# A change to a kernel

A Trainium2 kernel in raw Bass. Each change is traced through the code before it is run; then its result is given, and at the end why.

## The inputs

The reference program's inputs, by name, type and shape:

~~~text
x: float32 [64, 32, 512]
cond_128: float32 [64, 128]
fside_S_0: float32 [32]
L0_cond_W0: float32 [128, 128]
L0_cond_b0: float32 [128]
L0_cond_W1: float32 [128, 128]
L0_cond_b1: float32 [128]
L0_cond_W2: float32 [128, 8]
L0_cond_b2: float32 [8]
L0_cond_weight: float32 [8, 32, 32, 1]
L0_cond_bias_k: float32 [8, 32]
L0_attn_Wq: float32 [512, 512]
L0_attn_Wkv: float32 [512, 32]
L0_attn_Wo: float32 [512, 512]
L0_cond2_weight: float32 [32, 8, 9]
L0_cond2_c_weight: float32 [32, 128]
L0_ffn_W_org: float32 [512, 512]
L0_ffn_lora_down: float32 [8, 512, 64]
L0_ffn_lora_up: float32 [8, 64, 512]
L0_ffn_lora_keys: float32 [8, 128]
L0_ffn_Wq: float32 [128, 512]
~~~

## The kernel

This version passes the check below. Parts that the changes do not touch are left out, as marked.

~~~python
import concourse.bass as bass
from concourse import mybir
from contextlib import ExitStack
F32 = mybir.dt.float32
F32R = mybir.dt.float32r
ALU = mybir.AluOpType
ACT = mybir.ActivationFunctionType
AX = mybir.AxisListType
P = 128
BATCH, SEQ, DIM = 64, 32, 512
TOK = BATCH * SEQ
GROUPS = 8
GT = TOK // GROUPS
GB = GT // SEQ
NQ = GT // P
PH = DIM // P
HEADS, HD = 32, 16
HC = P // HD
PAIRS = GB // 2
EXPERTS, RANK = 8, 64
MIX = 8
HI, LO = 0, 1
START = dict(sel=128, qmask=16, condT=64, w0=128, w1=128, w2=8, b0=1, b1=1, b2=8, bank_bias=128, bank_w=256, kdiag=8,
             cwT=128, fside=1)
KEEP = dict(alibi=256, kvscale=1, quad=4, lane=4, even=1, odd=1, keysT=8, wq2=512, ones=128, ident=128)
def columns(pack):
    at, out = 0, {}
    for name, n in pack.items():
        out[name] = (at, at + n)
        at += n
    return out, at
START_AT, START_N = columns(START)
KEEP_AT, KEEP_N = columns(KEEP)
WEIGHTS = ["wq", "wo", "wd", "worg", "wu"]
def build(nc, x_d, start_d, keep_d, kvc_d, w_d, swap_d, out_d):
    ctx = ExitStack()
    with ctx:
        def sb(name, shape, dt=F32):
            return ctx.enter_context(nc.sbuf_tensor(name, shape, dt))
        def sem(name):
            return ctx.enter_context(nc.semaphore(name))
        W = {n: sb(n, [P, 2, PH, DIM], F32R) for n in WEIGHTS}
        wkv = sb("wkv", [P, 2, PH, 4, 2 * HD], F32R)
        wconv = sb("wconv", [P, 2, 3, P], F32R)
        keep = sb("keep", [P, KEEP_N])
# ... lines 46 to 48 left out
        kdiag = sb("kdiag", [P, 2, HC, GT], F32R)
        vdiag = sb("vdiag", [P, 2, GB, 2, 4, HD], F32R)
        probsT = sb("probsT", [P, 2, GB, HC, SEQ], F32R)
        xphase = sb("xphase", [P, 2, GB, P + 2], F32R)
        staging = sb("staging", [P, 3, DIM])
        xin = sb("xin", [P, NQ * DIM])
        x1 = sb("x1", [P, NQ, DIM])
        tmp = sb("tmp", [P, 2, DIM])
        soft = sb("soft", [P, 5, DIM])
        aggb = sb("aggb", [P, TOK])
        ctxb = sb("ctxb", [P, BATCH])
        mixd = sb("mixd", [P, 2, NQ, 4, SEQ], F32R)
        mix_att = sb("mix_att", [P, BATCH // 4, MIX])
        mix_a = sb("mix_a", [P, NQ, SEQ])
        mix_hl = sb("mix_hl", [P, 2, NQ, SEQ], F32R)
        smx = sb("smx", [P, PAIRS, 2 * HC])
        ssum = sb("ssum", [P, PAIRS, 2 * HC])
        srec = sb("srec", [P, PAIRS, 2 * HC])
        ysum = sb("ysum", [P, PH, GB])
        co = sb("co", [P, 4, GB * EXPERTS])
        comx = sb("comx", [P, 3, GB])
        coef = sb("coef", [P, 2, EXPERTS // 2, GB])
        attd = sb("attd", [P, BATCH // 4])
        mixs = sb("mixs", [P, 24])
        keep_bank = sb("keep_bank", [P, SEQ * MIX])
        hmlp = aggb[:, 0:2 * BATCH].rearrange("p (a b) -> p a b", a=2)
        diag_att = aggb[:, DIM:DIM + BATCH // 4 * MIX]
        start = soft[:, 3:5, :].rearrange("p a b -> p (a b)")
        def st(name):
            a, b = START_AT[name]
            return start[:, a:b]
        def kp(name):
            a, b = KEEP_AT[name]
            return keep[:, a:b]
        def q_half(s, k):
            return q_x[:, s, :].rearrange("p (b c s) -> p b c s", b=GB, c=PH)[:, :, 2 * k:2 * k + 2, :]
        def av_part(half, q):
            return avbank[q][0:64].rearrange("p a (b h s) -> p (a b) h s", b=2, h=HC)[:, :, 4 * half:4 * half + 4]
        def o_of(b):
            return q_x[:].rearrange("p s (c n) -> p s c n", c=PH) if is_last(b) else o_h
        def x1_of(b):
            return staging if is_last(b) else x1
        def attn_row(b, q):
            return sc[q] if is_last(b) else row[q]
        def is_last(b):
            return isinstance(b, int) and b == GROUPS - 1
        def o_part(b, s, half, q):
            return o_of(b)[64 * half:64 * half + 64, s, :, q * P:(q + 1) * P].rearrange("p h (s b) -> p b h s", b=4)
        def yt_view(q):
            return ytbank[q].rearrange("p (b t o) -> p b t o", b=4, t=PH)
        def y_part(s, q):
            return c1_y[:, s, :, q * P:(q + 1) * P].rearrange("p t (o b) -> p b t o", b=4)
        ones = kp("ones")
        kvt = tmp[:, 0, 0:GT]
        kv_hl = soft[:, 3, :].bitcast(F32R).rearrange("p (s n) -> p s n", s=2)
        vnat = tmp[:, 1, :]
        kv_in = tmp[:, 0, 0:128].rearrange("p (t n) -> p t n", t=PH)
        def pb(name, banks=1):
            return ctx.enter_context(nc.psum_tensor(name, [P, banks, DIM], F32))
        feat, score, aux = pb("feat", 2), pb("score", 2), pb("aux", 2)
        rows = [pb(f"rows{q}") for q in range(NQ)]
        feat, sc = [feat[:, k, :] for k in range(2)], [score[:, k, :] for k in range(2)]
        row = [r[:, 0, :] for r in rows]
        small = aux[:, 1, :]
        ybank = [aux[:, 0, :], feat[0]]
        ytbank = [feat[1], aux[:, 0, :]]
        avbank = [score, aux]
        start_in, keep_in, kvc_in = sem("start_in"), sem("keep_in"), sem("kvc_in")
        stage_in = [sem(f"stage_in{u}") for u in range(7)]
        x_in, x1_in = sem("x_in"), [sem(f"x1_in{q}") for q in range(NQ)]
        k_spread = sem("k_spread")
        xph_in = [sem(f"xph_in{q}") for q in range(NQ)]
        out_done = [sem(f"out_done{q}") for q in range(NQ)]
        zeroed, wu_lo = sem("zeroed"), sem("wu_lo")
        w_hi, w_lo, kvc_hi, kvc_lo = sem("w_hi"), sem("w_lo"), sem("kvc_hi"), sem("kvc_lo")
        mlp_mm, mlp_act, mixs_dve, mixs_exp, bank_kept = (sem("mlp_mm"), sem("mlp_act"), sem("mixs_dve"),
                                                          sem("mixs_exp"), sem("bank_kept"))
        ctx_mm, ctx_done = sem("ctx_mm"), sem("ctx_done")
        agg_outer, agg_mm, agg_done = sem("agg_outer"), sem("agg_mm"), sem("agg_done")
        mix_prod, mix_red, mix_split, mix_ready = (sem("mix_prod"), sem("mix_red"), sem("mix_split"),
                                                   sem("mix_ready"))
        x_hi, x_lo = sem("x_hi"), sem("x_lo")
        c1_mm, c1_t, c1_hi, c1_lo = sem("c1_mm"), sem("c1_t"), sem("c1_hi"), sem("c1_lo")
        kv_mm, kv_t, kv_hi, kv_lo, v_tr, v_ready = (sem("kv_mm"), sem("kv_t"), sem("kv_hi"), sem("kv_lo"),
                                                    sem("v_tr"), sem("v_ready"))
        q_mm, q_hi, q_lo = sem("q_mm"), sem("q_hi"), sem("q_lo")
        s_mm, s_bias, s_max, s_sub, s_exp, s_sum, s_rec, s_norm, s_tr, p_hi, p_lo01, p_lo23 = (
            sem("s_mm"), sem("s_bias"), sem("s_max"), sem("s_sub"), sem("s_exp"), sem("s_sum"),
            sem("s_rec"), sem("s_norm"), sem("s_tr"), sem("p_hi"), sem("p_lo01"), sem("p_lo23"))
        av_mm, o_hi, o_lo = sem("av_mm"), sem("o_hi"), sem("o_lo")
        wo_mm, x1_add = sem("wo_mm"), sem("x1_add")
        xph_hi, xph_lo = sem("xph_hi"), sem("xph_lo")
        y_mm, y_t, yt_mm, y_sum, y_hi, y_lo = sem("y_mm"), sem("y_t"), sem("yt_mm"), sem("y_sum"), sem("y_hi"), sem("y_lo")
        co_mm, co_dve, co_exp = sem("co_mm"), sem("co_dve"), sem("co_exp")
        h_mm, h_t, h_hi, h_lo = sem("h_mm"), sem("h_t"), sem("h_hi"), sem("h_lo")
        out_mm, out_add = sem("out_mm"), sem("out_add")
        swap_out = [sem(f"swap_out{q}") for q in range(NQ)]
        swap_rows = [swap_d[q].rearrange("t i m j -> (i m) t j") for q in range(NQ)]
        swap_cols = [swap_d[q].rearrange("t i m j -> (t i) (m j)") for q in range(NQ)]
        x_g = x_d.rearrange("(g q p) c -> p g q c", q=NQ, p=P)
        out_g = out_d.rearrange("(g q p) c -> p g q c", q=NQ, p=P)
        NW = len(WEIGHTS) * PH
        SLOT = [n % 5 for n in range(NW)]
        SLOT[17:20] = [5, 6, 2]
        X1_FREE = 15
        LAST_LO = 17
        def stage(n):
            u = SLOT[n]
            return staging[:, u, :] if u < 3 else x1[:, u - 3, :] if u < 5 else tmp[:, u - 5, :]
        def uses(n):
            before = [m for m in range(n) if SLOT[m] == SLOT[n]]
            return len(before) + 1, (before[-1] if before else None)
        NB4 = BATCH // 4
        CO = 9
        block = ctx.enter_context(nc.Block())
        @block.sync
        def _(sp):
            sp.dma_start(start[:, 0:START_N], start_d).then_inc(start_in, 16)
            def load_weight(n):
                before = uses(n)[1]
                if before is not None:
                    sp.wait_ge(w_hi, before + 1)
                    sp.wait_ge(w_lo, before + 1)
                name, c = WEIGHTS[n // PH], n % PH
                sp.dma_start(stage(n), w_d[name][:, c * DIM:(c + 1) * DIM]).then_inc(stage_in[SLOT[n]], 16)
            def spread_k(g, heads):
                sp.wait_ge(kv_hi, g + 1)
                sp.wait_ge(kv_lo, g + 1)
                for h in heads:
                    src = 32 * (h % 4)
                    sp.dma_start(kdiag[HD * h:HD * (h + 1), :, h, :].bitcast(F32),
                                 kv_hl[src:src + HD, :, :].bitcast(F32)).then_inc(k_spread, 16)
            def load_x(g):
                sp.dma_start(xin[:].rearrange("p (q c) -> p q c", q=NQ),
                             x_g[:, bass.ds(g, 1)].squeeze(1)).then_inc(x_in, 16)
            def load_x1(g, q):
                sp.dma_start(x1_of(g)[:, q, :], x_g[:, bass.ds(g, 1), q].squeeze(1)).then_inc(x1_in[q], 16)
            def by_phase(b, g=None):
                for q in range(NQ):
                    sp.wait_ge(x1_add, NQ * b + q + 1)
                    sp.dma_start(swap_rows[q], x1_of(b)[:, q, :].rearrange("p (t j) -> p t j", t=PH)).then_inc(swap_out[q], 16)
                for q in range(NQ):
                    sp.wait_ge(swap_out[q], 16 * (b + 1))
                    sp.dma_start(xin[:, q * DIM:(q + 1) * DIM], swap_cols[q]).then_inc(xph_in[q], 16)
                if g is not None:
                    spread_k(g, range(HC))
            def store(b, last):
                for q in range(NQ):
                    sp.wait_ge(out_add, NQ * b + q + 1)
                    sp.dma_start(out_g[:, bass.ds(b, 1), q].squeeze(1), x1_of(b)[:, q, :]).then_inc(out_done[q], 16)
                for q in range(NQ):
                    sp.wait_ge(out_done[q], 16 * (b + 1))
                    if not last:
                        load_x1(b + 1, q)
            for n in range(14):
                load_weight(n)
            sp.wait_ge(zeroed, 3)
            spread_k(0, range(HC))
            sp.wait_ge(x_hi, 1)
# ... lines 208 to 218 left out
            with sp.Fori(1, GROUPS - 1) as g:
                by_phase(g - 1, g)
                sp.wait_ge(xph_hi, NQ * g)
                sp.wait_ge(xph_lo, NQ * g)
                load_x(g + 1)
                store(g - 1, False)
            by_phase(GROUPS - 2, GROUPS - 1)
            sp.wait_ge(mix_red, GROUPS)
            for q in range(NQ):
                load_x1(GROUPS - 1, q)
            sp.wait_ge(xph_hi, NQ * (GROUPS - 1))
            sp.wait_ge(xph_lo, NQ * (GROUPS - 1))
            by_phase(GROUPS - 1)
            store(GROUPS - 2, True)
            store(GROUPS - 1, True)
        @block.tensor
        def _(pe):
            def split_mm(out, a_hi, a_lo, b_hi, b_lo, first, last):
                pe.matmul(out, a_hi, b_hi, start=first, stop=False)
                pe.matmul(out, a_hi, b_lo, start=False, stop=False)
                return pe.matmul(out, a_lo, b_hi, start=False, stop=last)
            pe.wait_ge(start_in, 16)
            pe.matmul(small[:, 0:BATCH], st("w0"), st("condT"), start=True, stop=True).then_inc(mlp_mm, 1)
            pe.matmul(sc[0][:, 0:BATCH], st("cwT"), st("condT"), start=True, stop=True).then_inc(ctx_mm, 1)
            pe.wait_ge(mlp_act, 1)
            pe.matmul(small[:, 0:BATCH], st("w1"), hmlp[:, 0, :], start=True, stop=True).then_inc(mlp_mm, 1)
            pe.wait_ge(mlp_act, 2)
            pe.matmul(small[0:BATCH, 0:MIX], hmlp[:, 1, :], st("w2"), start=True, stop=True).then_inc(mlp_mm, 1)
            pe.wait_ge(mixs_dve, 7)
            pe.matmul(small[:, 0:NB4 * MIX], st("sel")[0:BATCH, :], diag_att[0:BATCH, :],
                      start=True, stop=True).then_inc(mlp_mm, 1)
            def agg_part(c):
                pe.wait_ge(agg_outer, c + 1)
                if c == 0:
                    pe.wait_ge(keep_in, 16)
                    pe.wait_ge(ctx_done, 1)
                if c >= 2:
                    pe.wait_ge(agg_done, c - 1)
                pe.matmul(sc[c % 2], ones, aggb[:, c * DIM:(c + 1) * DIM], start=True, stop=True).then_inc(agg_mm, 1)
            def mix(g):
                pe.wait_ge(x_hi, g + 1)
                pe.wait_ge(x_lo, NQ * (g + 1))
                pe.wait_ge(mix_ready, g + 1)
                for k in range(2):
                    for t in range(2 * k, 2 * k + 2):
                        for q in range(NQ):
                            at = (t % 2) * GT + q * P
                            xs = [q_x[:, s, q * DIM + t * P:q * DIM + (t + 1) * P] for s in (HI, LO)]
                            ms = [mixd[:, s, q].rearrange("p a b -> p (a b)") for s in (HI, LO)]
                            mm = split_mm(feat[k][:, at:at + P], xs[HI], xs[LO], ms[HI], ms[LO], True, True)
                    mm.then_inc(c1_mm, 1)
            def kv_and_q(g):
                pe.wait_ge(kvc_hi, 1)
                pe.wait_ge(kvc_lo, 1)
                for t in range(PH):
                    if t % 2 == 0:
                        pe.wait_ge(c1_hi, 2 * g + t // 2 + 1)
                        pe.wait_ge(c1_lo, 2 * g + t // 2 + 1)
                    ws = [wkv[:, s, t].rearrange("p r n -> p (r n)") for s in (HI, LO)]
                    mm = split_mm(small[:, 0:GT], ws[HI], ws[LO], c1_y[:, HI, t, :], c1_y[:, LO, t, :],
                                  t == 0, t == PH - 1)
                mm.then_inc(kv_mm, 1)
                pe.wait_ge(w_hi, PH)
                pe.wait_ge(w_lo, PH)
                for c in range(PH):
                    for t in range(PH):
                        ws = [W["wq"][:, s, t, c * P:(c + 1) * P] for s in (HI, LO)]
                        at = (c % 2) * GT
                        mm = split_mm(feat[c // 2][:, at:at + GT], ws[HI], ws[LO],
                                      c1_y[:, HI, t, :], c1_y[:, LO, t, :], t == 0, t == PH - 1)
                    if c % 2:
                        mm.then_inc(q_mm, 1)
            def scores(g, p):
                if p == 0:
                    pe.wait_ge(q_hi, 2 * (g + 1))
                    pe.wait_ge(q_lo, 2 * (g + 1))
                    pe.wait_ge(k_spread, 16 * HC * (g + 1))
                if p >= 2:
                    pe.wait_ge(s_bias, PAIRS * g + p - 1)
                for b in (2 * p, 2 * p + 1):
                    qs = [q_x[:, s, b * P:(b + 1) * P] for s in (HI, LO)]
                    ks = [kdiag[:, s, :, b * SEQ:(b + 1) * SEQ] for s in (HI, LO)]
                    at = (b % 2) * GT
                    mm = split_mm(sc[p % 2][:, at:at + GT], qs[HI], qs[LO], ks[HI], ks[LO], True, True)
                mm.then_inc(s_mm, 1)
            def attend(b, q):
                pe.wait_ge(v_ready, b + 1)
                pe.wait_ge(p_hi, PAIRS * b + 2 * q + 2)
                pe.wait_ge(p_lo01 if q == 0 else p_lo23, 2 * (b + 1))
                for m in range(4):
                    n = 4 * q + m
                    vs = [vdiag[:, s, n].rearrange("p z c d -> p (z c d)") for s in (HI, LO)]
                    ps = [probsT[:, s, n].rearrange("p a b -> p (a b)") for s in (HI, LO)]
                    mm = split_mm(avbank[q][:, m // 2, m % 2 * GT:(m % 2 + 1) * GT],
                                  vs[HI], vs[LO], ps[HI], ps[LO], True, True)
                mm.then_inc(av_mm, 1)
            def out_proj(b):
                pe.wait_ge(w_hi, 2 * PH)
                pe.wait_ge(w_lo, 2 * PH)
                for q in range(NQ):
                    pe.wait_ge(o_hi, 2 * (NQ * b + q + 1))
                    pe.wait_ge(o_lo, 2 * (NQ * b + q + 1))
                    for c in range(PH):
                        os = [o_of(b)[:, s, c, q * P:(q + 1) * P] for s in (HI, LO)]
                        mm = split_mm(attn_row(b, q), os[HI], os[LO], W["wo"][:, HI, c, :], W["wo"][:, LO, c, :],
                                      c == 0, c == PH - 1)
                    mm.then_inc(wo_mm, 1)
            def conv(b, with_front):
                for q in range(NQ):
                    pe.wait_ge(xph_hi, NQ * b + q + 1)
                    pe.wait_ge(xph_lo, NQ * b + q + 1)
                    if q == 1 and with_front:
                        pe.wait_ge(q_hi, 2 * (b + 1) + 1)
                        pe.wait_ge(q_lo, 2 * (b + 1) + 1)
                    for k in range(3):
                        xs = [xphase[:, s, 4 * q:4 * q + 4, k:k + P] for s in (HI, LO)]
                        mm = split_mm(ybank[q], wconv[:, HI, k, :], wconv[:, LO, k, :], xs[HI], xs[LO],
                                      k == 0, k == 2)
                    mm.then_inc(y_mm, 1)
            def transpose_y(b, q, with_front):
                pe.wait_ge(y_t, NQ * b + q + 1)
                if q == 0 and with_front:
                    pe.wait_ge(q_lo, 2 * (b + 1) + 2)
                for m in range(4):
                    mm = pe.transpose(ytbank[q][:, m * P:(m + 1) * P], tmp[:, q, m * P:(m + 1) * P], kp("ident"))
                mm.then_inc(yt_mm, 1)
            def coef_query(b):
                pe.wait_ge(y_sum, NQ * (b + 1))
                for t in range(PH):
                    mm = pe.matmul(small[:, 0:GB], kp("wq2")[:, t * P:(t + 1) * P], ysum[:, t, :],
                                   start=(t == 0), stop=(t == PH - 1))
                mm.then_inc(co_mm, 1)
            def coef_scores(b):
                pe.wait_ge(co_dve, CO * b + 2)
                pe.matmul(small[:, 64:64 + GB * EXPERTS], ones, co[:, 1, :], start=True, stop=True)\
                  .then_inc(co_mm, 1)
            def lora_down(b, k):
                pe.wait_ge(w_hi, 3 * PH)
                pe.wait_ge(w_lo, 3 * PH)
                pe.wait_ge(y_hi, NQ * (b + 1))
                pe.wait_ge(y_lo, NQ * (b + 1))
                for e in (2 * k, 2 * k + 1):
                    for t in range(PH):
                        ws = [W["wd"][:, s, t, e * P:(e + 1) * P] for s in (HI, LO)]
                        at = (e % 2) * GT
                        mm = split_mm(feat[k][:, at:at + GT], ws[HI], ws[LO],
                                      c1_y[:, HI, t, :], c1_y[:, LO, t, :], t == 0, t == PH - 1)
                mm.then_inc(h_mm, 1)
            def base(b, q):
                if q == 0:
                    pe.wait_ge(w_hi, 4 * PH)
                    pe.wait_ge(w_lo, 4 * PH)
                pe.wait_ge(y_hi, NQ * b + q + 1)
                pe.wait_ge(y_lo, NQ * b + q + 1)
                if is_last(b):
                    pe.wait_ge(out_add, NQ * b)
                for t in range(PH):
                    ys = [c1_y[:, s, t, q * P:(q + 1) * P] for s in (HI, LO)]
                    split_mm(row[q], ys[HI], ys[LO], W["worg"][:, HI, t, :], W["worg"][:, LO, t, :],
                             t == 0, False)
            def lora_up(b):
                pe.wait_ge(w_hi, NW)
                pe.wait_ge(w_lo, LAST_LO)
                pe.wait_ge(wu_lo, NW - LAST_LO)
                for k in range(2):
                    pe.wait_ge(h_hi, 2 * b + k + 1)
                    pe.wait_ge(h_lo, 2 * b + k + 1)
                    for q in range(NQ):
                        for e in (2 * k, 2 * k + 1):
                            hs = [o_h[:, s, e, q * P:(q + 1) * P] for s in (HI, LO)]
                            mm = split_mm(row[q], hs[HI], hs[LO], W["wu"][:, HI, e, :], W["wu"][:, LO, e, :],
                                          False, e == PH - 1)
                        if k == 1:
                            mm.then_inc(out_mm, 1)
            agg_part(0)
            mix(0)
            kv_and_q(0)
            for c in range(1, 4):
                agg_part(c)
            pe.wait_ge(zeroed, 3)
            pe.wait_ge(agg_done, 4)
            for p in range(PAIRS):
                scores(0, p)
            def front_and_back(g):
                b = g - 1
                attend(b, 0)
                mix(g)
                attend(b, 1)
                out_proj(b)
                kv_and_q(g)
                conv(b, True)
                transpose_y(b, 0, True)
                scores(g, 0)
                transpose_y(b, 1, True)
                scores(g, 1)
                base(b, 0)
                scores(g, 2)
                scores(g, 3)
                coef_query(b)
                base(b, 1)
                coef_scores(b)
                lora_down(b, 0)
                lora_down(b, 1)
            with pe.Fori(1, GROUPS - 1) as g:
                front_and_back(g)
                lora_up(g - 1)
            front_and_back(GROUPS - 1)
            b = GROUPS - 1
            attend(b, 0)
            attend(b, 1)
            out_proj(b)
            lora_up(b - 1)
            conv(b, False)
            transpose_y(b, 0, False)
            transpose_y(b, 1, False)
            base(b, 0)
            coef_query(b)
            base(b, 1)
            coef_scores(b)
            lora_down(b, 0)
            lora_down(b, 1)
            lora_up(b)
        @block.scalar
        def _(act):
            def copy(out, in_):
                return act.activation(out, in_, ACT.Copy)
            act.dma_start(xin[:].rearrange("p (q c) -> p q c", q=NQ), x_g[:, 0]).then_inc(x_in, 16)
            act.dma_start(tmp[:, 0, :], kvc_d).then_inc(kvc_in, 16)
            act.dma_start(keep[:], keep_d).then_inc(keep_in, 16)
            def split_weight(n):
                act.wait_ge(stage_in[SLOT[n]], 16 * uses(n)[0])
                copy(W[WEIGHTS[n // PH]][:, HI, n % PH, :], stage(n)).then_inc(w_hi, 1)
            def x_split(g):
                act.wait_ge(x_in, 16 * (g + 1))
                copy(q_x[:, HI, :], xin[:]).then_inc(x_hi, 1)
            def aggb_copy(c):
                act.wait_ge(agg_mm, c + 1)
                copy(aggb[:, c * DIM:(c + 1) * DIM], sc[c % 2]).then_inc(agg_done, 1)
            def c1_split(g):
                for k in range(2):
                    act.wait_ge(c1_t, 2 * g + k + 1)
                    copy(c1_y[:, HI, 2 * k:2 * k + 2, :].rearrange("p a b -> p (a b)"),
                         tmp[:, k, :]).then_inc(c1_hi, 1)
            def kv_split(g):
                act.wait_ge(kv_t, g + 1)
                copy(kv_hl[:, HI, :], kvt).then_inc(kv_hi, 1)
            def q_split(g, k):
                act.wait_ge(q_mm, 2 * g + k + 1)
                copy(q_half(HI, k), feat[k].rearrange("p (c b s) -> p b c s", c=2, b=GB)).then_inc(q_hi, 1)
            def exp(g, p):
                act.wait_ge(s_sub, PAIRS * g + p + 1)
                act.activation(soft[:, p % 3, :], soft[:, p % 3, :], ACT.Exp).then_inc(s_exp, 1)
            def probs_split(g, p):
                act.wait_ge(s_tr, PAIRS * g + p + 1)
                copy(probsT[:, HI, 2 * p:2 * p + 2].rearrange("p a b c -> p (a b c)"),
                     soft[:, 3 + p % 2, :]).then_inc(p_hi, 1)
            def o_split(b, q):
                act.wait_ge(av_mm, NQ * b + q + 1)
                for half in range(2):
                    copy(o_part(b, HI, half, q), av_part(half, q)).then_inc(o_hi, 1)
            def xph_split(b, q):
                act.wait_ge(xph_in[q], 16 * (b + 1))
                copy(xphase[:, HI, 4 * q:4 * q + 4, 1:P + 1],
                     xin[:, q * DIM:(q + 1) * DIM].rearrange("p (b j) -> p b j", b=4)).then_inc(xph_hi, 1)
            def y_split(b, q):
                act.wait_ge(yt_mm, NQ * b + q + 1)
                copy(y_part(HI, q), yt_view(q)).then_inc(y_hi, 1)
            def coef_exp(b):
                act.wait_ge(co_dve, CO * b + 4)
                act.activation(co[:, 3, :], co[:, 2, :], ACT.Exp,
                               scale=1.0 / (SEQ * 128.0 ** 0.5)).then_inc(co_exp, 1)
            def h_split(b, k):
                act.wait_ge(h_t, 2 * b + k + 1)
                copy(o_h[:, HI, 2 * k:2 * k + 2, :].rearrange("p a b -> p (a b)"),
                     tmp[:, k, :]).then_inc(h_hi, 1)
# ... lines 494 to 519 left out
            act.wait_ge(mlp_mm, 1)
            act.activation(hmlp[:, 0, :], small[:, 0:BATCH], ACT.Gelu, bias=st("b0")).then_inc(mlp_act, 1)
            act.wait_ge(kvc_in, 16)
            copy(wkv[:, HI], kv_in.unsqueeze(2).to_broadcast((P, PH, 4, 2 * HD)))
            copy(wconv[:, HI].rearrange("p a b -> p (a b)"), tmp[:, 0, 128:512]).then_inc(kvc_hi, 1)
            act.wait_ge(mlp_mm, 2)
            act.activation(hmlp[:, 1, :], small[:, 0:BATCH], ACT.Gelu, bias=st("b1")).then_inc(mlp_act, 1)
            split_weight(0)
            split_weight(1)
# ... lines 529 to 578 left out
        def _(pool):
            def lo_of(out, whole, hi):
                return pool.tensor_tensor(out, whole, hi.bitcast(F32), ALU.subtract)
            pool.memset(kdiag[:].bitcast(F32).rearrange("p a b c -> p (a b c)"), 0.0).then_inc(zeroed, 1)
            pool.memset(vdiag[:].bitcast(F32).rearrange("p s b z c d -> p (s b z c d)"), 0.0).then_inc(zeroed, 1)
            pool.memset(xphase[:, :, :, 0:P + 2:P + 1].bitcast(F32), 0.0).then_inc(zeroed, 1)
            def split_weight(n):
                pool.wait_ge(w_hi, n + 1)
                pool.wait_ge(w_lo, n)
                w = W[WEIGHTS[n // PH]]
                lo_of(w[:, LO, n % PH, :], stage(n), w[:, HI, n % PH, :]).then_inc(w_lo, 1)
            def x_split(g, q):
                pool.wait_ge(x_hi, g + 1)
                sl = slice(q * DIM, (q + 1) * DIM)
                lo_of(q_x[:, LO, sl], xin[:, sl], q_x[:, HI, sl]).then_inc(x_lo, 1)
            def mix_product(g, products):
                for q in range(NQ):
                    last = pool.tensor_tensor(
                        products[:, q * 256:(q + 1) * 256].rearrange("p (o k) -> p o k", k=MIX),
                        mix_att[:, bass.ds(NQ * g + q, 1), :].to_broadcast((P, SEQ, MIX)),
                        keep_bank[:].rearrange("p (o k) -> p o k", k=MIX), ALU.mult)
                last.then_inc(mix_prod, 1)
            def mix_diag(g):
                pool.wait_ge(mix_split, 2 * (g + 1))
                pool.tensor_tensor(
                    mixd[:].rearrange("p s q m o -> p (s q) m o"),
                    mix_hl[:].bitcast(F32).rearrange("p s q o -> p (s q) o").unsqueeze(2)
                    .to_broadcast((P, 2 * NQ, 4, SEQ)),
                    kp("lane").unsqueeze(1).unsqueeze(3).to_broadcast((P, 2 * NQ, 4, SEQ)),
                    ALU.mult).then_inc(mix_ready, 1)
            def c1_split(g):
                for k in range(2):
                    pool.wait_ge(c1_hi, 2 * g + k + 1)
                    sl = [c1_y[:, s, 2 * k:2 * k + 2, :].rearrange("p a b -> p (a b)") for s in (HI, LO)]
                    lo_of(sl[LO], tmp[:, k, :], sl[HI]).then_inc(c1_lo, 1)
            def v_spread(g):
                pool.wait_ge(zeroed, 3)
                pool.wait_ge(v_tr, g + 1)
                pool.tensor_tensor(
                    vdiag[:, :, :, 0].rearrange("p s b c d -> p (s b) c d"),
                    vnat.rearrange("p (n e) -> p n e", e=2 * HD)[:, :, HD:2 * HD].unsqueeze(2)
                    .to_broadcast((P, 2 * GB, 4, HD)),
                    kp("quad").unsqueeze(1).unsqueeze(3).to_broadcast((P, 2 * GB, 4, HD)),
                    ALU.mult).then_inc(v_ready, 1)
            def heads(ap):
                return ap.rearrange("p (h k) -> p h k", k=SEQ)
            def s_subtract(g, p):
                pool.wait_ge(s_max, PAIRS * g + p + 1)
                s = heads(soft[:, p % 3, :])
                pool.tensor_tensor(s, s, smx[:, p, :].unsqueeze(2).to_broadcast((P, 2 * HC, SEQ)),
                                   ALU.subtract).then_inc(s_sub, 1)
            def probs_rest(g, p):
                pool.wait_ge(p_hi, PAIRS * g + p + 1)
                sl = [probsT[:, s, 2 * p:2 * p + 2].rearrange("p a b c -> p (a b c)") for s in (HI, LO)]
                lo_of(sl[LO], soft[:, 3 + p % 2, :], sl[HI]).then_inc(p_lo01, 1)
            def s_normalize(g, p):
                pool.wait_ge(s_rec, PAIRS * g + p + 1)
                s = heads(soft[:, p % 3, :])
                pool.tensor_tensor(s, s, srec[:, p, :].unsqueeze(2).to_broadcast((P, 2 * HC, SEQ)),
                                   ALU.mult).then_inc(s_norm, 1)
            pool.wait_ge(kvc_hi, 1)
            lo_of(wkv[:, LO], kv_in.unsqueeze(2).to_broadcast((P, PH, 4, 2 * HD)), wkv[:, HI])
# ... lines 641 to 645 left out
            for c in range(4):
                pool.tensor_tensor(
                    aggb[:, c * DIM:(c + 1) * DIM].rearrange("p (q n) -> p q n", q=4),
                    attd[:, 4 * c:4 * c + 4].unsqueeze(2).to_broadcast((P, 4, P)),
                    st("bank_bias").unsqueeze(1).to_broadcast((P, 4, P)), ALU.mult).then_inc(agg_outer, 1)
                if c == 0:
                    pool.wait_ge(keep_in, 16)
# ... lines 653 to 699 left out
        def _(dve):
            add, sub, mult = ALU.add, ALU.subtract, ALU.mult
            def heads(ap):
                return ap.rearrange("p (h k) -> p h k", k=SEQ)
            def split_weight(n, done=w_lo):
                dve.wait_ge(w_hi, n + 1)
                w = W[WEIGHTS[n // PH]]
                dve.tensor_tensor(w[:, LO, n % PH, :], stage(n), w[:, HI, n % PH, :].bitcast(F32), sub)\
                   .then_inc(done, 1)
            dve.wait_ge(start_in, 16)
            dve.tensor_copy(keep_bank[:], st("bank_w")).then_inc(bank_kept, 1)
            dve.wait_ge(ctx_mm, 1)
            dve.tensor_scalar(ctxb[:], sc[0][:, 0:BATCH], st("fside"), None, add).then_inc(ctx_done, 1)
            split_weight(0)
            split_weight(1)
            lg, B = mixs[0:BATCH], BATCH
            dve.wait_ge(mlp_mm, 3)
            dve.tensor_tensor(lg[:, 0:MIX], small[0:B, 0:MIX], st("b2")[0:B, :], add).then_inc(mixs_dve, 1)
            dve.wait_ge(mixs_dve, 1)
            dve.tensor_reduce(lg[:, 16:17], lg[:, 0:MIX], AX.X, ALU.max).then_inc(mixs_dve, 1)
            dve.wait_ge(mixs_dve, 2)
            dve.tensor_scalar(lg[:, 0:MIX], lg[:, 0:MIX], lg[:, 16:17], None, sub).then_inc(mixs_dve, 1)
            dve.wait_ge(mixs_exp, 1)
            dve.tensor_reduce(lg[:, 17:18], lg[:, 8:8 + MIX], AX.X, add).then_inc(mixs_dve, 1)
            dve.wait_ge(mixs_dve, 4)
            dve.reciprocal(lg[:, 18:19], lg[:, 17:18]).then_inc(mixs_dve, 1)
            dve.wait_ge(mixs_dve, 5)
            dve.tensor_scalar(lg[:, 0:MIX], lg[:, 8:8 + MIX], lg[:, 18:19], None, mult).then_inc(mixs_dve, 1)
            dve.wait_ge(mixs_dve, 6)
            dve.tensor_tensor(diag_att[0:B, :].rearrange("p (q k) -> p q k", k=MIX),
# ... lines 730 to 748 left out
            dve.tensor_tensor(diag_att.rearrange("p (q k) -> p q k", k=MIX), mix_att[:],
                              st("kdiag").unsqueeze(1).to_broadcast((P, NB4, MIX)), mult).then_inc(mixs_dve, 1)
            dve.wait_ge(mixs_dve, 9)
            dve.tensor_reduce(attd[:], diag_att.rearrange("p (q k) -> p q k", k=MIX), AX.X, add)\
# ... lines 753 to 762 left out
            def c1_bias(g, first):
                for k in range(2):
                    if first:
                        dve.wait_ge(agg_done, 1)
                    dve.wait_ge(c1_mm, 2 * g + k + 1)
                    dve.tensor_tensor(tmp[:, k, :].rearrange("p (t n) -> p t n", t=2),
                                      feat[k].rearrange("p (t n) -> p t n", t=2),
                                      aggb[:, bass.ds(g * GT, GT)].unsqueeze(1).to_broadcast((P, 2, GT)), add)\
                       .then_inc(c1_t, 1)
            def kv(g):
                dve.wait_ge(kv_mm, g + 1)
                dve.tensor_scalar(kvt, small[:, 0:GT], kp("kvscale"), None, mult).then_inc(kv_t, 1)
                dve.wait_ge(kv_hi, g + 1)
                dve.tensor_tensor(kv_hl[:, LO, :], kvt, kv_hl[:, HI, :].bitcast(F32), sub).then_inc(kv_lo, 1)
                dve.wait_ge(kv_lo, g + 1)
                dve.transpose(vnat, kv_hl.bitcast(F32).rearrange("p s n -> p (s n)")).then_inc(v_tr, 1)
            def q_rest(g, k):
                dve.wait_ge(q_hi, 2 * g + k + 1)
                dve.tensor_tensor(q_half(LO, k), feat[k].rearrange("p (c b s) -> p b c s", c=2, b=GB),
                                  q_half(HI, k).bitcast(F32), sub).then_inc(q_lo, 1)
            def xph_rest(b, q):
                dve.wait_ge(xph_hi, NQ * b + q + 1)
                dve.tensor_tensor(xphase[:, LO, 4 * q:4 * q + 4, 1:P + 1],
                                  xin[:, q * DIM:(q + 1) * DIM].rearrange("p (b j) -> p b j", b=4),
                                  xphase[:, HI, 4 * q:4 * q + 4, 1:P + 1].bitcast(F32), sub).then_inc(xph_lo, 1)
            def h_rest(b, k):
                dve.wait_ge(h_hi, 2 * b + k + 1)
                sl = [o_h[:, s, 2 * k:2 * k + 2, :].rearrange("p a b -> p (a b)") for s in (HI, LO)]
                dve.tensor_tensor(sl[LO], tmp[:, k, :], sl[HI].bitcast(F32), sub).then_inc(h_lo, 1)
            def s_shifted(g, p, first):
                n = PAIRS * g + p
                dve.wait_ge(s_mm, n + 1)
                if p == 3:
                    dve.wait_ge(s_tr, n - 2)
                elif not first:
                    dve.wait_ge(s_tr, PAIRS * g)
                s = soft[:, p % 3, :]
                dve.tensor_tensor(s.rearrange("p (b n) -> p b n", b=2), sc[p % 2].rearrange("p (b n) -> p b n", b=2),
                                  kp("alibi").unsqueeze(1).to_broadcast((P, 2, GT)), add).then_inc(s_bias, 1)
            def s_maximum(g, p):
                dve.wait_ge(s_bias, PAIRS * g + p + 1)
                dve.tensor_reduce(smx[:, p, :], heads(soft[:, p % 3, :]), AX.X, ALU.max).then_inc(s_max, 1)
            def s_biased(g, p, first):
                s_shifted(g, p, first)
                s_maximum(g, p)
            def s_total(g, p):
                n = PAIRS * g + p
                dve.wait_ge(s_exp, n + 1)
                dve.tensor_reduce(ssum[:, p, :], heads(soft[:, p % 3, :]), AX.X, add).then_inc(s_sum, 1)
                dve.wait_ge(s_sum, n + 1)
                dve.reciprocal(srec[:, p, :], ssum[:, p, :]).then_inc(s_rec, 1)
            def s_transpose(g, p, first):
                n = PAIRS * g + p
                dve.wait_ge(s_norm, n + 1)
                if p < 2:
                    if not first:
                        dve.wait_ge(p_lo23, 2 * g + p - 1)
                else:
                    dve.wait_ge(p_lo01, 2 * g + p - 1)
                dve.transpose(soft[:, 3 + p % 2, :], soft[:, p % 3, :]).then_inc(s_tr, 1)
            def probs_rest(g, p):
                dve.wait_ge(p_hi, PAIRS * g + p + 1)
                sl = [probsT[:, s, 2 * p:2 * p + 2].rearrange("p a b c -> p (a b c)") for s in (HI, LO)]
                dve.tensor_tensor(sl[LO], soft[:, 3 + p % 2, :], sl[HI].bitcast(F32), sub)\
                   .then_inc(p_lo01 if p < 2 else p_lo23, 1)
            def o_rest(b, q):
                dve.wait_ge(o_hi, 2 * (NQ * b + q + 1))
                for half in range(2):
                    dve.tensor_tensor(o_part(b, LO, half, q), av_part(half, q),
                                      o_part(b, HI, half, q).bitcast(F32), sub).then_inc(o_lo, 1)
            def attn_residual(b, q):
                dve.wait_ge(x1_in[q], 16 * (b + 1))
                dve.wait_ge(wo_mm, NQ * b + q + 1)
                dve.tensor_tensor(x1_of(b)[:, q, :], attn_row(b, q), x1_of(b)[:, q, :], add).then_inc(x1_add, 1)
            def y_context(b, with_front):
                for q in range(NQ):
# ... lines 839 to 843 left out
                        dve.wait_ge(h_lo, 2 * b)
                    dve.tensor_tensor(
                        tmp[:, q, :].rearrange("p (b j) -> p b j", b=4), ybank[q].rearrange("p (b j) -> p b j", b=4),
                        ctxb[:, bass.ds(b * GB + 4 * q, 4)].unsqueeze(2).to_broadcast((P, 4, P)), add)\
                       .then_inc(y_t, 1)
            def y_rest(b, q):
                dve.wait_ge(yt_mm, NQ * b + q + 1)
                dve.wait_ge(y_hi, NQ * b + q + 1)
                dve.tensor_tensor(y_part(LO, q), yt_view(q), y_part(HI, q).bitcast(F32), sub).then_inc(y_lo, 1)
            def y_total(b):
                for q in range(NQ):
                    dve.tensor_reduce(ysum[:, :, 4 * q:4 * q + 4],
                                      ytbank[q].rearrange("p (b t o) -> p t b o", b=4, t=PH), AX.X, add)\
                       .then_inc(y_sum, 1)
            def coef_1(b):
                dve.wait_ge(co_mm, 2 * b + 1)
                dve.tensor_copy(co[:, 0, 0:GB], small[:, 0:GB]).then_inc(co_dve, 1)
                dve.wait_ge(co_dve, CO * b + 1)
                dve.tensor_tensor(co[:, 1, :].rearrange("p (b e) -> p b e", e=EXPERTS),
                                  co[:, 0, 0:GB].unsqueeze(2).to_broadcast((P, GB, EXPERTS)),
                                  kp("keysT").unsqueeze(1).to_broadcast((P, GB, EXPERTS)), mult)\
                   .then_inc(co_dve, 1)
            def coef_2(b):
                lg = small[:, 64:64 + GB * EXPERTS].rearrange("p (b e) -> p b e", e=EXPERTS)
                ex = co[:, 3, :].rearrange("p (b e) -> p b e", e=EXPERTS)
                dve.wait_ge(co_mm, 2 * b + 2)
                dve.tensor_reduce(comx[:, 0, :], lg, AX.X, ALU.max).then_inc(co_dve, 1)
                dve.wait_ge(co_dve, CO * b + 3)
                dve.tensor_tensor(co[:, 2, :].rearrange("p (b e) -> p b e", e=EXPERTS), lg,
                                  comx[:, 0, :].unsqueeze(2).to_broadcast((P, GB, EXPERTS)), sub)\
                   .then_inc(co_dve, 1)
                return ex
            def coef_3(b):
                ex = co[:, 3, :].rearrange("p (b e) -> p b e", e=EXPERTS)
                dve.wait_ge(co_exp, b + 1)
                dve.tensor_reduce(comx[:, 1, :], ex, AX.X, add).then_inc(co_dve, 1)
                dve.wait_ge(co_dve, CO * b + 5)
                dve.reciprocal(comx[:, 2, :], comx[:, 1, :]).then_inc(co_dve, 1)
                dve.wait_ge(co_dve, CO * b + 6)
                dve.tensor_tensor(ex, ex, comx[:, 2, :].unsqueeze(2).to_broadcast((P, GB, EXPERTS)), mult)\
                   .then_inc(co_dve, 1)
                dve.wait_ge(co_dve, CO * b + 7)
                pairs = co[:, 3, :].rearrange("p (b c e) -> p c b e", c=EXPERTS // 2, e=2)
                dve.tensor_scalar(coef[:, 0], pairs[:, :, :, 0], kp("even"), None, mult).then_inc(co_dve, 1)
                dve.wait_ge(co_dve, CO * b + 8)
                dve.scalar_tensor_tensor(out=coef[:, 1], in0=pairs[:, :, :, 1], scalar=kp("odd"),
                                         in1=coef[:, 0], op0=mult, op1=add).then_inc(co_dve, 1)
            def hidden(b, k):
                dve.wait_ge(h_mm, 2 * b + k + 1)
                dve.wait_ge(co_dve, CO * (b + 1))
                dve.wait_ge(yt_mm, NQ * b + k + 1)
                dve.tensor_tensor(
                    tmp[:, k, :].rearrange("p (e s b) -> p e s b", s=SEQ, b=4),
                    feat[k].rearrange("p (e s b) -> p e s b", s=SEQ, b=4),
                    coef[:, 1, 2 * k:2 * k + 2, :].rearrange("p e (q b) -> p (e q) b", b=4).unsqueeze(2)
                    .to_broadcast((P, 2 * NQ, SEQ, 4)), mult)\
                   .then_inc(h_t, 1)
            def out_residual(b, q):
                dve.wait_ge(out_mm, NQ * b + q + 1)
                dve.wait_ge(xph_in[q], 16 * (b + 1))
                dve.tensor_tensor(x1_of(b)[:, q, :], row[q], x1_of(b)[:, q, :], add).then_inc(out_add, 1)
            c1_bias(0, True)
            for k in range(2):
                dve.wait_ge(c1_hi, k + 1)
                sl = [c1_y[:, s, 2 * k:2 * k + 2, :].rearrange("p a b -> p (a b)") for s in (HI, LO)]
                dve.tensor_tensor(sl[LO], tmp[:, k, :], sl[HI].bitcast(F32), sub).then_inc(c1_lo, 1)
            for n in range(7, 10):
                split_weight(n)
            dve.wait_ge(keep_in, 16)
            kv(0)
            split_weight(10)
            q_rest(0, 0)
            split_weight(11)
            q_rest(0, 1)
            mix_reduce(1, tmp[:, 0, :])
            s_biased(0, 0, True)
            s_biased(0, 1, True)
            s_total(0, 0)
            s_biased(0, 2, True)
            s_total(0, 1)
            s_transpose(0, 0, True)
            s_biased(0, 3, True)
            s_total(0, 2)
            s_transpose(0, 1, True)
            s_total(0, 3)
            s_transpose(0, 2, True)
            s_transpose(0, 3, True)
            probs_rest(0, 2)
            probs_rest(0, 3)
            for n in range(LAST_LO, NW):
                split_weight(n, wu_lo)
            dve.wait_ge(wu_lo, NW - LAST_LO)
            def body(g, last):
                b = g - 1
# ... lines 938 to 949 left out
                q_rest(g, 1)
                y_context(b, True)
                y_rest(b, 0)
                s_biased(g, 0, False)
# ... lines 954 to 1019 left out
def kernel(**inputs):
# ... lines 1021 to 1025 left out
    J = DIM // PH
    def by_phase(rows):
        return rows.reshape(J, PH, -1)
    def cols_by_phase(m):
        return m.reshape(m.shape[0], J, PH).transpose(0, 2, 1).reshape(m.shape[0], DIM)
    def spread_rows(m, n=P):
        return np.broadcast_to(m.reshape(1, -1), (n, m.size))
    x = a["x"].reshape(BATCH // 4, 4, SEQ, DIM).transpose(0, 2, 1, 3).reshape(TOK, DIM)
    x = np.ascontiguousarray(cols_by_phase(x))
    wo = a["L0_attn_Wo"].reshape(4, 2, 4, HD, DIM).transpose(1, 0, 3, 2, 4)
    down = a["L0_ffn_lora_down"].transpose(1, 0, 2).reshape(DIM, EXPERTS * RANK)
    up = a["L0_ffn_lora_up"].reshape(PH, P, DIM).transpose(1, 0, 2)
    weights = {
        "wq": by_phase(a["L0_attn_Wq"]),
        "wo": cols_by_phase(np.ascontiguousarray(wo).reshape(-1, DIM)),
        "wd": by_phase(down),
        "worg": by_phase(cols_by_phase(np.ascontiguousarray(a["L0_ffn_W_org"].T))),
        "wu": cols_by_phase(np.ascontiguousarray(up).reshape(-1, DIM)),
    }
    weights = {k: np.ascontiguousarray(v.reshape(P, PH * DIM)) for k, v in weights.items()}
    conv_w = a["L0_cond2_weight"]
    width, taps = conv_w.shape[1], conv_w.shape[2]
    wconv = np.zeros((PH, SEQ, 3, PH, SEQ), f32)
    for r in range(PH):
        for tap in range(taps):
            m = r + tap - taps // 2
            for o in range(SEQ):
                i0 = o // width * width
                wconv[m % PH, i0:i0 + width, m // PH + 1, r, o] = conv_w[o, :, tap]
    kvc = np.concatenate([by_phase(a["L0_attn_Wkv"]).reshape(P, -1), wconv.reshape(P, -1)], axis=1)
    p = np.arange(P)
    first = 2.0 ** (-2.0 ** (-(np.log2(HEADS) - 3)))
    slopes = np.array([first ** (i + 1) for i in range(HEADS)], dtype=f32)
    pos = np.arange(SEQ)
    far = (pos[None, :] - pos[:, None]).astype(f32)
    alibi = slopes.reshape(4, 1, HC, 1) * far[None, :, None, :]
    alibi = np.where((far <= 0)[None, :, None, :], alibi, f32(-1e30)).astype(f32).reshape(P, HC * SEQ)
    kernels = a["L0_cond_weight"][..., 0]
    bank_bias = np.zeros((SEQ, 4, 4, SEQ), f32)
# ... lines 1065 to 1068 left out
    qmask = np.zeros((P, BATCH // 4), f32)
    qmask[0:BATCH] = np.arange(BATCH)[:, None] // 4 == np.arange(BATCH // 4)[None, :]
    start = dict(
        sel=sel, qmask=qmask, condT=a["cond_128"].T, w0=a["L0_cond_W0"], w1=a["L0_cond_W1"], w2=a["L0_cond_W2"],
        b0=a["L0_cond_b0"].reshape(P, 1), b1=a["L0_cond_b1"].reshape(P, 1), b2=spread_rows(a["L0_cond_b2"]),
        bank_bias=bank_bias.reshape(P, P),
        bank_w=np.repeat(kernels.transpose(2, 1, 0).reshape(SEQ, SEQ * MIX), 4, axis=0),
        kdiag=(p[:, None] // 4 == np.arange(MIX)[None, :]).astype(f32),
        cwT=np.tile(a["L0_cond2_c_weight"].T, (1, PH)), fside=np.tile(a["fside_S_0"], PH).reshape(P, 1))
    keep = dict(
        alibi=alibi, kvscale=np.where(p % 32 < HD, HD ** -0.5, 1.0).astype(f32).reshape(P, 1),
        quad=(p[:, None] // 32 == np.arange(4)[None, :]).astype(f32),
        lane=(p[:, None] % 4 == np.arange(4)[None, :]).astype(f32),
        even=(p < RANK).astype(f32).reshape(P, 1), odd=(p >= RANK).astype(f32).reshape(P, 1),
        keysT=a["L0_ffn_lora_keys"].T,
        wq2=by_phase(np.ascontiguousarray(a["L0_ffn_Wq"].T)).reshape(P, -1), ones=np.ones((P, P), f32),
        ident=np.eye(P, dtype=f32))
    arrays = {
        "x": x,
        "start": np.concatenate([start[n] for n in START], axis=1),
        "keep": np.concatenate([keep[n] for n in KEEP], axis=1),
        "kvc": kvc, **weights,
    }
    arrays = {f"in_{k}": np.ascontiguousarray(v) for k, v in arrays.items()}
    nc = bacc.Bacc("TRN2", target_bir_lowering=False, num_devices=1)
    d = {k: nc.dram_tensor(k, v.shape, F32, kind="ExternalInput").ap() for k, v in arrays.items()}
    out = nc.dram_tensor("out", (TOK, DIM), F32, kind="ExternalOutput").ap()
    swap = nc.dram_tensor("swap", (NQ, PH, SEQ, 4, J), F32, kind="Internal").ap()
    build(nc, d["in_x"], d["in_start"], d["in_keep"], d["in_kvc"], {n: d[f"in_{n}"] for n in WEIGHTS}, swap, out)
    r = run_bass_kernel_spmd(nc, [arrays], core_ids=[0])
    got = r.results[0]["out"]
    got = got.reshape(BATCH // 4, SEQ, 4, PH, J).transpose(0, 2, 1, 4, 3)
    return np.ascontiguousarray(got).reshape(BATCH, SEQ, DIM)
~~~

## The check

Each version is built for the chip and then run in the instruction-level simulator with its race detector on. The run must end, and the outputs must be finite and agree with the reference within bounds. A version can fail by a data race, a semaphore race, a deadlock, NaN or inf, wrong values, a read of memory that it has not written, or a refusal by the build. The simulator fills memory that was never written with NaN and refuses most reads of bytes that still belong to an earlier tile. The race detector takes semaphore waits and drains, with what follows from them, as order. Queue order serves between TensorE's matmuls and transposes, except in the row-tile case below; on another engine it does not order a compute instruction's write after an earlier compute instruction's read, whatever the distance. It also counts as data races, when nothing orders them, two engines on one PSUM bank and 32-partition quadrant, reads included; two matmuls from different row tiles of one tiling mode into one bank and quadrant; and two Pool instructions in which different Q7 cores both read or both write the same 16 partitions, the cores being counted from each operand's start partition. A wait on an engine's compute instruction covers its earlier compute instructions. Most reads of SBUF or PSUM bytes last written under another tensor's name are refused, padding included.

## Change 1, to the kernel above

~~~diff
--- before.py
+++ after.py
@@ -66,6 +66,7 @@
         srec = sb("srec", [P, PAIRS, 2 * HC])
         ysum = sb("ysum", [P, PH, GB])
         co = sb("co", [P, 4, GB * EXPERTS])
+        expert_w = sb("expert_w", [P, PH, EXPERTS])
         comx = sb("comx", [P, 3, GB])
         coef = sb("coef", [P, 2, EXPERTS // 2, GB])
         attd = sb("attd", [P, BATCH // 4])
@@ -99,6 +100,7 @@
         def y_part(s, q):
             return c1_y[:, s, :, q * P:(q + 1) * P].rearrange("p t (o b) -> p b t o", b=4)
         ones = kp("ones")
+        expert_prod = kp("wq2")[:, 0:PH * GB * EXPERTS]
         kvt = tmp[:, 0, 0:GT]
         kv_hl = soft[:, 3, :].bitcast(F32R).rearrange("p (s n) -> p s n", s=2)
         vnat = tmp[:, 1, :]
@@ -119,7 +121,7 @@
         k_spread = sem("k_spread")
         xph_in = [sem(f"xph_in{q}") for q in range(NQ)]
         out_done = [sem(f"out_done{q}") for q in range(NQ)]
-        zeroed, wu_lo = sem("zeroed"), sem("wu_lo")
+        zeroed, wu_lo, expert_mm, expert_done = sem("zeroed"), sem("wu_lo"), sem("expert_mm"), sem("expert_done")
         w_hi, w_lo, kvc_hi, kvc_lo = sem("w_hi"), sem("w_lo"), sem("kvc_hi"), sem("kvc_lo")
         mlp_mm, mlp_act, mixs_dve, mixs_exp, bank_kept = (sem("mlp_mm"), sem("mlp_act"), sem("mixs_dve"),
                                                           sem("mixs_exp"), sem("bank_kept"))
@@ -342,16 +344,9 @@
                 for m in range(4):
                     mm = pe.transpose(ytbank[q][:, m * P:(m + 1) * P], tmp[:, q, m * P:(m + 1) * P], kp("ident"))
                 mm.then_inc(yt_mm, 1)
-            def coef_query(b):
-                pe.wait_ge(y_sum, NQ * (b + 1))
-                for t in range(PH):
-                    mm = pe.matmul(small[:, 0:GB], kp("wq2")[:, t * P:(t + 1) * P], ysum[:, t, :],
-                                   start=(t == 0), stop=(t == PH - 1))
-                mm.then_inc(co_mm, 1)
             def coef_scores(b):
                 pe.wait_ge(co_dve, CO * b + 2)
-                pe.matmul(small[:, 64:64 + GB * EXPERTS], ones, co[:, 1, :], start=True, stop=True)\
-                  .then_inc(co_mm, 1)
+                pe.matmul(small[:, 0:GB * EXPERTS], ones, co[:, 0, :], start=True, stop=True).then_inc(co_mm, 1)
             def lora_down(b, k):
                 pe.wait_ge(w_hi, 3 * PH)
                 pe.wait_ge(w_lo, 3 * PH)
@@ -391,6 +386,10 @@
                         if k == 1:
                             mm.then_inc(out_mm, 1)
             agg_part(0)
+            for t in range(PH):
+                mm = pe.matmul(row[0][:, t * EXPERTS:(t + 1) * EXPERTS], kp("wq2")[:, t * P:(t + 1) * P], kp("keysT"),
+                               start=True, stop=True)
+            mm.then_inc(expert_mm, 1)
             mix(0)
             kv_and_q(0)
             for c in range(1, 4):
@@ -414,7 +413,6 @@
                 base(b, 0)
                 scores(g, 2)
                 scores(g, 3)
-                coef_query(b)
                 base(b, 1)
                 coef_scores(b)
                 lora_down(b, 0)
@@ -432,7 +430,6 @@
             transpose_y(b, 0, False)
             transpose_y(b, 1, False)
             base(b, 0)
-            coef_query(b)
             base(b, 1)
             coef_scores(b)
             lora_down(b, 0)
@@ -856,17 +853,18 @@
                                       ytbank[q].rearrange("p (b t o) -> p t b o", b=4, t=PH), AX.X, add)\
                        .then_inc(y_sum, 1)
             def coef_1(b):
-                dve.wait_ge(co_mm, 2 * b + 1)
-                dve.tensor_copy(co[:, 0, 0:GB], small[:, 0:GB]).then_inc(co_dve, 1)
+                dve.wait_ge(y_sum, NQ * (b + 1))
+                dve.tensor_tensor(expert_prod.rearrange("p (t b e) -> p t b e", t=PH, b=GB),
+                                  ysum[:].unsqueeze(3).to_broadcast((P, PH, GB, EXPERTS)),
+                                  expert_w[:].unsqueeze(2).to_broadcast((P, PH, GB, EXPERTS)), mult)\
+                   .then_inc(co_dve, 1)
                 dve.wait_ge(co_dve, CO * b + 1)
-                dve.tensor_tensor(co[:, 1, :].rearrange("p (b e) -> p b e", e=EXPERTS),
-                                  co[:, 0, 0:GB].unsqueeze(2).to_broadcast((P, GB, EXPERTS)),
-                                  kp("keysT").unsqueeze(1).to_broadcast((P, GB, EXPERTS)), mult)\
+                dve.tensor_reduce(co[:, 0, :], expert_prod.rearrange("p (t n) -> p n t", t=PH), AX.X, add)\
                    .then_inc(co_dve, 1)
             def coef_2(b):
-                lg = small[:, 64:64 + GB * EXPERTS].rearrange("p (b e) -> p b e", e=EXPERTS)
+                lg = small[:, 0:GB * EXPERTS].rearrange("p (b e) -> p b e", e=EXPERTS)
                 ex = co[:, 3, :].rearrange("p (b e) -> p b e", e=EXPERTS)
-                dve.wait_ge(co_mm, 2 * b + 2)
+                dve.wait_ge(co_mm, b + 1)
                 dve.tensor_reduce(comx[:, 0, :], lg, AX.X, ALU.max).then_inc(co_dve, 1)
                 dve.wait_ge(co_dve, CO * b + 3)
                 dve.tensor_tensor(co[:, 2, :].rearrange("p (b e) -> p b e", e=EXPERTS), lg,
@@ -909,6 +907,9 @@
                 dve.tensor_tensor(sl[LO], tmp[:, k, :], sl[HI].bitcast(F32), sub).then_inc(c1_lo, 1)
             for n in range(7, 10):
                 split_weight(n)
+            dve.wait_ge(expert_mm, 1)
+            dve.tensor_copy(expert_w[:], row[0][:, 0:PH * EXPERTS].rearrange("p (t e) -> p t e", t=PH))\
+               .then_inc(expert_done, 1)
             dve.wait_ge(keep_in, 16)
             kv(0)
             split_weight(10)
@@ -1081,7 +1082,7 @@
         lane=(p[:, None] % 4 == np.arange(4)[None, :]).astype(f32),
         even=(p < RANK).astype(f32).reshape(P, 1), odd=(p >= RANK).astype(f32).reshape(P, 1),
         keysT=a["L0_ffn_lora_keys"].T,
-        wq2=by_phase(np.ascontiguousarray(a["L0_ffn_Wq"].T)).reshape(P, -1), ones=np.ones((P, P), f32),
+        wq2=cols_by_phase(np.ascontiguousarray(a["L0_ffn_Wq"])), ones=np.ones((P, P), f32),
         ident=np.eye(P, dtype=f32))
     arrays = {
         "x": x,
~~~

### Trace

1. Hunks in order.
- New SBUF tensor `expert_w`, [128, 4, 8] fp32, 128 bytes per partition.
- New view `expert_prod`, the first 4·8·8 = 256 columns of `kp("wq2")` inside `keep`.
- New semaphores `expert_mm`, `expert_done`.
- PE: `coef_query` removed, with its wait on `y_sum` and one `co_mm` increment per group; `coef_scores` now writes `small[:, 0:64]` from `co[:, 0, :]`.
- PE prologue: four matmuls into `row[0][:, 8t:8t+8]` from `wq2` and `keysT`; the last increments `expert_mm`.
- Two calls of `coef_query` removed.
- DVE `coef_1`: product `ysum` × `expert_w` into `expert_prod`, then a reduce into `co[:, 0, :]`.
- DVE `coef_2`: reads `small[:, 0:64]`, waits `co_mm >= b + 1`.
- DVE prologue: waits `expert_mm`, copies `row[0][:, 0:32]` to `expert_w`, increments `expert_done`.
- Host: new layout of `wq2`.

2. Arithmetic. Do the scores keep their value? Old: `wq2[j, t*128+o] = Wq[o, 4j+t]`, and the score was the sum over o of keys[e,o] times the sum over j,t of Wq[o,4j+t]·ysum[j,t,b]. New: `cols_by_phase` gives `wq2[o, t*128+j] = Wq[o, 4j+t]`, shape [128, 512]. The matmul contracts partitions o, so `expert_w[j,t,e]` is the sum over o of Wq[o,4j+t]·keysT[o,e]. The product is laid out (t b e); the view `"p (t n) -> p n t"` sums over t into 64 columns (b e), and `co` rows hold GB·EXPERTS = 64. `ones` sums over j. Same value, only the rounding order differs.

3. Prologue matmuls, inputs. `agg_part(0)` holds `pe.wait_ge(keep_in, 16)` for c == 0, ahead of them on PE, so `wq2`, `keysT` are loaded. Operands are SBUF fp32, output PSUM, 8 columns each.

4. Four `start=True` matmuls in one bank. The Trainium skill, PSUM — Partial Sum Buffer, states that a first matmul clears written-bits over the bank but leaves data. Columns 0–7, 8–15, 16–23, 24–31 are disjoint and nothing accumulates, so all four results stay readable. The increment sits on the last matmul, and a wait on it covers the earlier three.

5. `row[0]` after the copy. Who writes it next? `out_proj(0)` in `front_and_back(1)`. PE reaches it after `attend(0, 0)`, which waits `v_ready >= 1`; Pool's `v_spread` waits `v_tr >= 1`, raised by the DVE transpose in `kv(0)`, later on DVE than the copy. That wait covers the copy, so the PE write follows the read. In the printed lines no other engine touches `row[0]` earlier.

6. Deadlock at `dve.wait_ge(expert_mm, 1)`? The matmuls stand before `mix(0)`, and DVE has already waited `c1_mm` from `mix(0)` in `c1_bias(0, True)`. The wait is met on arrival.

7. `expert_w` write, then read on DVE. Nothing printed waits on `expert_done`. Is the read in `coef_1(0)` ordered? In `kv(0)`, right after the copy, `dve.wait_ge(kv_lo, g + 1)` waits on a later DVE instruction, which covers the copy. Ordered by that line; the semaphore ends at 1 unused.

8. `expert_prod` overwrites `keep`. Columns: alibi 0–255, kvscale 256, quad 257–260, lane 261–264, even 265, odd 266, keysT 267–274, wq2 275–786. The write covers 275–530, all inside `wq2`, under the name `keep`. The only printed reader of `wq2` is now the prologue matmul, and DVE waited `expert_mm` long before. Across groups: the product of b+1 overwrites what the reduce of b read; `dve.wait_ge(co_dve, CO * b + 3)` in `coef_2(b)` covers it (counts 3, 30, 57 for b = 0, 3, 6).

9. `ysum`. `coef_1` waits `y_sum >= 2, 8, 16` for b = 0, 3, 7, matching two increments per `y_total`. The next `y_total(b+1)` overwrites `ysum` after DVE's own wait `co_dve >= 9b+1` on the product. Closed in both directions.

10. Counts. `co_dve` still gets 2 + 2 + 5 = 9 per group, equal to `CO`. `co_mm` gets one per group; `coef_2` waits 1, 4, 8 for b = 0, 3, 7, and 8 matmuls are issued. `co[:, 0, :]` is rewritten by the reduce of b+1 after DVE waited `co_mm >= b+1`, which is the PE read. Other waits on `co_mm` in `body` cannot be seen.

11. Removed wait `pe.wait_ge(y_sum, NQ * (b + 1))`. What did it order? Writing `small` (bank `aux[:, 1]`) after DVE's reads; `y_total` reads `feat[1]` and `aux[:, 0]`, which PE later rewrites.
- `base(b, 1)` now runs without it; it writes `row[1]` and reads `c1_y` behind `y_hi`, `y_lo`; `y_total` touches neither.
- `coef_scores(b)` waits `co_dve >= 9b+2`, the reduce in `coef_1`, which follows DVE's wait on `y_sum`. So `lora_down(b, 1)` into `feat[1]` and the next `attend` into `aux` still follow `y_total`.
No order is lost, since only `base(b, 1)` lies between the old wait and this one.

12. `small[:, 0:64]`. Earlier users of the bank: `kv(g)` reads `small[:, 0:256]` on DVE; `o_split` and `o_rest` of q = 1 read `aux` both banks. `kv(g)` raises `kv_lo`, SP's `spread_k` waits on it, PE's `scores(g, 0)` waits `k_spread`, before `coef_scores(b)`. ACT's reads are covered by `o_hi` waits in `out_proj`, DVE's by `o_lo`. In the tail (b = 7) `out_proj(7)` precedes as well. After: `coef_2(b)` reads, then `attend(b+1, 1)` writes `aux`. PE issues `lora_up(b)` first in the loop, waiting `h_hi`, from `h_t`, from `hidden`, which waits `co_dve >= 9(b+1)`. In the tail `attend(7, 1)` comes before `lora_up(6)`; is it after `coef_2(6)`? It waits `p_lo23 >= 16`, from DVE `probs_rest(7, 3)`, whose place against `coef_2(6)` is in left-out lines. The bank is the one read before the change, at columns 64–127, and `attend` writes all 512 columns of it, so both ranges need the same order, and the change touches no wait on that path.

13. Position of `coef_1` in `body` is left out. It formerly waited on PE work behind `y_sum`, so `y_total(b)` precedes it on DVE; the new wait needs less. `coef_scores` now needs only DVE progress, so no new cycle.

14. Legality and space. The product has three free dimensions, both inputs in SBUF from partition 0. `expert_prod` starts at byte 1100 of `keep`, a multiple of 4. SBUF growth is 128 bytes; lines 46–48 are left out, so the total cannot be formed. Placing the scratch in `keep` suggests space is tight. Two more semaphores; the printed ones number about 80.

15. Weighing. No fault follows from the printed lines. The riskiest new access is the DVE write of `expert_prod` over `wq2`, closed by `dve.wait_ge(expert_mm, 1)`; next is the read of `expert_w`, closed by `dve.wait_ge(kv_lo, g + 1)`. Residual risk lies in SBUF space and the unseen `body`. The forecast is a pass.

Verdict before the run: it passes the check (chance of passing: 82 in 100).

### Result

The version passed the check.

## Why change 1 passed

A near version failed with a data race:

~~~text
RaceCondition: Single-core race (core 0)
READ(keep) without proper synchronization with prior op WRITE(keep) which is DVE instruction #161, but this READ is only synchronized with DVE instructions through #159.
Prior Instruction I-2016 : DVE TensorTensor wait:S[y_sum]>=R[DVE_tmp_1900] out=[dt.float32@keep_set+275:[[1043, 128], [1, 256]]] in=[dt.float32@ysum_set:[[32, 128], [1, 32], [0, 8]], dt.float32@expert_w_set:[[32, 128], [8, 4], [0, 8], [1, 8]]] op=AluOpType.mult  update:S[co_dve]++1
[cut]
~~~

From that version to this one:

~~~diff
--- before.py
+++ after.py
@@ -162,5 +162,5 @@
             return len(before) + 1, (before[-1] if before else None)
         NB4 = BATCH // 4
-        CO = 8
+        CO = 9
         block = ctx.enter_context(nc.Block())
         @block.sync
~~~

The weakest place is `coef_1`. VectorE writes `expert_prod` and then reads it back in the `tensor_reduce`. The only wait between the two is `dve.wait_ge(co_dve, CO * b + 1)`. It holds because the rewrite still increments `co_dve` 2 + 2 + 5 = 9 times per group, which equals `CO = 9`. The product of group b therefore brings the count to exactly 9b + 1.

The near version has `CO = 8`. For b = 0 the wait is still 1. For b = 1 it asks for 9, which group 0 has already supplied, while the product is increment 10, so the wait passes without covering it.

The message names that write. I-2016 waits on `y_sum`, multiplies `ysum` by `expert_w`, and writes 256 columns at `keep_set+275`, where `wq2` starts in the 1043-column `keep`. It is DVE #161, and the read is synchronized only through #159. The reader is cut from the message; it is likely the reduce, likely in group 1.

The rule comes from the check's description, and the message fits it: a read needs a wait or an explicit drain that covers the write, even on the same engine, TensorE's matmuls and transposes among themselves excepted. The Trainium skill, VectorE: DVE Perf Modes, agrees: the pipeline drain does not make a same-engine read-after-write safe on trn2. Behaviour on a chip: not run.

The trace in hindsight. Step 10 decided it, counting "2 + 2 + 5 = 9 per group, equal to `CO`". Step 9 tied `co_dve >= 9b+1` to the product, but only for `ysum`. No step set out the product-to-reduce read of `expert_prod`, and step 15 left it out of its ranking, though the near version fails on that write.

Step 14 is false in "the printed ones number about 80": the count is 91 with the two new ones.

Steps 10, 12 and 13 rested partly on the left-out `body`, and step 14 on left-out allocations. For the check, the pass settles SBUF space, unseen `co_mm` waits and the order of `attend(7, 1)` against `coef_2(6)`.

To carry over. When a change rewrites instructions that increment a semaphore whose waits are written as stride × trip + offset, recount the increments per trip against the stride. Then test each same-engine write-then-read wait at trip 1, since the stride vanishes at trip 0.
